# A change to a kernel

A Trainium2 kernel in raw Bass. Each change is traced through the code before it is run; then its result is given, and at the end why.

## The kernel

This version passes the check below. Parts that the changes do not touch are left out, as marked.

~~~python
from contextlib import ExitStack
import concourse.bass as bass
from concourse import mybir
P = 128
F32, F16 = mybir.dt.float32, mybir.dt.float16
I32, U32 = mybir.dt.int32, mybir.dt.uint32
ALU = mybir.AluOpType
ACT = mybir.ActivationFunctionType
AX = mybir.AxisListType
ENG = mybir.EngineType
ds = bass.ds
W_SCALE = 64.0
Y_SCALE = 16.0
INV_SCALE = 16384.0
EPS = 1e-5
FAR = 1.0e6
def ceil_div(a, b):
    return -(-a // b)
def wait_from_first(eng, sem, value):
    if not (isinstance(value, int) and value <= 0):
        eng.wait_ge(sem, value)
def build(nc, a, out):
    N, D = a["x"].shape
    E = a["src"].shape[0]
    R = a["L0_gnn_W"].shape[0]
    NX = a["L0_ffn_Wr"].shape[1]
    H = a["L0_ffn_W1"].shape[2]
    NT = ceil_div(N, P)
    LAST = N - (NT - 1) * P
    ET = ceil_div(E, P)
    EC = ceil_div(ET, P)
    KC = D // P
    HC = H // P
    UNROLL = 8
    COUNT_STEPS = ceil_div(ET + NT - 1, NT)
    GROUPS = ceil_div(ET + NT - 1, UNROLL)
    PAIRS = GROUPS * UNROLL
    PW = max(COUNT_STEPS * NT, PAIRS + UNROLL)
    PW = ceil_div(PW, UNROLL) * UNROLL
    DUMMY = NT
    ST = (2 * N) // P + NX
    assert PW <= 512 and ST % 2 == 0 and KC == 2 and NT % 2 == 1 and D == 256
    x, src, dst, typ = a["x"], a["src"], a["dst"], a["edge_type_8"]
    y_table = nc.dram_tensor("y_table", (NT * P * R, 2 * D), F16).ap()
    xn_table = nc.dram_tensor("xn_table", (NT * P, D), F32).ap()
    with ExitStack() as whole:
        def sem(name):
            return whole.enter_context(nc.semaphore(name))
        def sb(name, shape, dt, ctx=whole):
            return ctx.enter_context(nc.sbuf_tensor(name, shape, dt))
        def ps(name, ctx, shape=(P, 512), dt=F32):
            return ctx.enter_context(nc.psum_tensor(name, list(shape), dt))
# ... lines 53 to 65 left out
        def link(dve, ins):
            done_steps[0] += 1
            ins.then_inc(steps, 1)
            dve.wait_ge(steps, done_steps[0])
# ... lines 70 to 82 left out
        with ExitStack() as to2:
# ... lines 84 to 89 left out
            with ExitStack() as s1:
# ... lines 91 to 138 left out
                FULL_C = E // (P * P)
                FULL_T = E // P - FULL_C * P
                TAIL = E - (E // P) * P
                with nc.Block() as block:
                    @block.sync
                    def _(sp):
                        sp.wait_ge(pads_set, 4)
                        for t, i in ((dst_i, dst), (src_i, src), (typ_i, typ)):
                            sp.dma_start(t[:, 0:FULL_C, :], i[0:FULL_C * P * P].rearrange(
                                "(c p e) -> p c e", c=FULL_C, p=P)).then_inc(edges_loaded, 16)
                            sp.dma_start(t[0:FULL_T, FULL_C, :], i[FULL_C * P * P:(E // P) * P].rearrange(
                                "(p e) -> p e", e=P)).then_inc(edges_loaded, 16)
                            sp.dma_start(t[FULL_T:FULL_T + 1, FULL_C, 0:TAIL], i[(E // P) * P:E].rearrange(
                                "(p e) -> p e", p=1)).then_inc(edges_loaded, 16)
                        sp.dma_start(xs[:, 0:NT - 1, :], x[0:(NT - 1) * P, :].rearrange(
                            "(t p) d -> p t d", p=P)).then_inc(x_loaded, 16)
                        sp.dma_start(xs[0:LAST, NT - 1, :], x[(NT - 1) * P:N, :]).then_inc(x_loaded, 16)
                        for c in range(KC):
                            sp.dma_start(wg32[:, c, 0:R, :], a["L0_gnn_W"][:, c * P:(c + 1) * P, :].rearrange(
                                "r k o -> k r o")).then_inc(wg_loaded, 16)
                            sp.dma_start(wg32[:, c, R, :], a["L0_gnn_W_root"][c * P:(c + 1) * P, :]
                                         ).then_inc(wg_loaded, 16)
                    @block.scalar
                    def _(act):
                        GB = KC * NX
                        act.dma_start(raw[0:GB, :], a["L0_ffn_ln_g"].rearrange("e (c k) -> (e c) k", k=P)
                                      ).then_inc(params_loaded, 16)
                        act.dma_start(raw[GB:2 * GB, :], a["L0_ffn_ln_b"].rearrange("e (c k) -> (e c) k", k=P)
                                      ).then_inc(params_loaded, 16)
                        act.dma_start(raw[2 * GB:, :], a["L0_ffn_b1"].rearrange("e (c k) -> (e c) k", k=P)
                                      ).then_inc(params_loaded, 16)
                        act.dma_start(bias_row[:], a["L0_gnn_bias"].partition_broadcast(P)).then_inc(rows_loaded, 16)
                        act.dma_start(br_row[:], a["L0_ffn_br"].partition_broadcast(P)).then_inc(rows_loaded, 16)
                        act.dma_start(wr[:], a["L0_ffn_Wr"].rearrange("(c k) e -> k c e", k=P)
                                      ).then_inc(rows_loaded, 16)
                        act.wait_ge(wg_loaded, 16 * 2 * KC)
                        for c in range(KC):
                            nc.scalar.activation(wgh[:, c, :], wg32[:, c, :, :].rearrange("p r o -> p (r o)"),
                                                 ACT.Copy, scale=W_SCALE).then_inc(wgh_ready, 1)
                        act.wait_ge(var_ready, 1)
                        nc.scalar.activation(std[:], var_eps[:], ACT.Sqrt).then_inc(root_ready, 1)
                        act.wait_ge(shift_ready, 1)
                        for t in range(NT):
                            nc.scalar.activation(xs[:, t, :], xs[:, t, :], ACT.Identity, bias=shift[:, t:t + 1],
                                                 scale=rstd[:, t:t + 1])
                    @block.gpsimd
                    def _(pool):
                        pool.memset(dst_i[:, EC - 1, :], -1).then_inc(pads_set, 1)
                        pool.memset(src_i[:, EC - 1, :], 0).then_inc(pads_set, 1)
                        pool.memset(typ_i[:, EC - 1, :], 0).then_inc(pads_set, 1)
                        pool.memset(xs[:, NT - 1, :], 0.0).then_inc(pads_set, 1)
                        pool.memset(zeros_h[:], 0.0)
                        pool.memset(ones[:], 1.0).then_inc(ident_base, 1)
                        imp = dict(allow_small_or_imprecise_dtypes=True)
                        pool.iota(iota_row[:], [[1, P]], base=0, channel_multiplier=0, **imp).then_inc(consts_ready, 1)
                        pool.iota(iota_h[:], [[1, P]], base=0, channel_multiplier=0, **imp).then_inc(consts_ready, 1)
                        pool.iota(iota_col[:], [[P, NT]], base=0, channel_multiplier=1, **imp).then_inc(consts_ready, 1)
                        pool.iota(iota_pair[:], [[1, PW]], base=0, channel_multiplier=0, **imp).then_inc(consts_ready, 1)
                        pool.iota(iota_rel[:], [[1, R]], base=0, channel_multiplier=0, **imp).then_inc(consts_ready, 1)
                        pool.iota(tile_no[:], [[P, EC]], base=0, channel_multiplier=1, **imp).then_inc(consts_ready, 1)
                        pool.wait_ge(ident_base, 1)
                        pool.affine_select(out=ident[:], in_=ones[:], compare_op=ALU.is_equal, fill=0.0,
                                           base=0, pattern=[[-1, P]], channel_multiplier=1).then_inc(consts_ready, 1)
                        pool.affine_select(out=ident_h[:], in_=ones[:], compare_op=ALU.is_equal, fill=0.0,
                                           base=0, pattern=[[-1, P]], channel_multiplier=1).then_inc(consts_ready, 1)
                        pool.affine_select(out=lower[:], in_=ones[:], compare_op=ALU.is_gt, fill=0.0,
                                           base=0, pattern=[[1, P]], channel_multiplier=-1).then_inc(consts_ready, 1)
                    @block.vector
                    def _(dve):
                        V = nc.vector
# ... lines 209 to 267 left out
                    def _(pe):
                        pe.wait_ge(consts_ready, 9)
                        pe.wait_ge(params_loaded, 48)
                        nr = raw.shape[0]
                        pe.transpose(p_par[:, 0:nr], raw[:], ident[0:nr, 0:nr]).then_inc(par_turned, 1)
                        pe.wait_ge(spans_ready, 1)
                        pe.matmul(p_prefix[:, 0:EC], lower[:], span[:], start=True, stop=True)
                        pe.matmul(p_total[:, 0:EC], ones[:], span[:], start=True, stop=True).then_inc(prefix_ready, 1)
                        pe.wait_ge(hot_ready, EC)
                        for t, p in ((off_f, p_off), (dst_f, p_dst), (seg_f, p_seg), (typ_f, p_typ)):
                            for c in range(EC):
                                mm = pe.matmul(p[:, 0:PW], t[:, c, :], pair_hot[:, c, :],
                                               start=(c == 0), stop=(c == EC - 1))
                            mm.then_inc(pair_cols_ready, 1)
            with ExitStack() as s2:
                CS, NY = COUNT_STEPS, R * D // 512
# ... lines 284 to 313 left out
                with nc.Block() as block:
# ... lines 315 to 354 left out
                    def _(act):
                        def split_hi(t, par):
                            wait_from_first(act, turned, t - 1)
                            nc.scalar.activation(parts[:, par, 0, :], tile_of(xs, t), ACT.Copy).then_inc(hi_split, 1)
                        def keep_turned(t, par):
                            act.wait_ge(turned, t + 1)
                            wait_from_first(act, root_made, t - 1)
                            nc.scalar.activation(xt[:, par, :], p_turn[:, 0:2 * KC * P], ACT.Copy).then_inc(xt_ready, 1)
                        def tick(t, half, par):
                            if is_tile(t + 2):
                                split_hi(t + 2, par)
                            if is_tile(t + 1):
                                keep_turned(t + 1, 1 - par)
                            wait_from_first(act, counts_made, t - 1)
                            nc.scalar.activation(rel_now[:, par, :, :], rel_hot[:, ds(t * CS, CS), :], ACT.Copy
                                                 ).then_inc(rels_set, 1)
                            wait_from_first(act, y_stored[par], 16 * half)
                            for q in range(NY):
                                act.wait_ge(y_made, NY * t + (q + 1))
                                nc.scalar.activation(ystage[:, par, 2 * q:2 * q + 2, 0, :],
                                                     p_y[q][:, :].rearrange("p (r d) -> p r d", d=D),
                                                     ACT.Copy, scale=Y_SCALE / W_SCALE).then_inc(y_hi, 1)
                        split_hi(0, 0)
                        split_hi(1, 1)
                        keep_turned(0, 0)
                        over_tiles(act, tick)
                    @block.sync
                    def _(sp):
                        def tick(t, half, par):
                            sp.wait_ge(y_lo, NY * t + NY)
                            row = y_rows[t, :, :] if isinstance(t, int) else \
                                y_rows[ds(t, 1), :, :].rearrange("a p d -> (a p) d")
                            sp.dma_start(row, ystage[:, par, :, :, :].rearrange("p r i d -> p (r i d)")
                                         ).then_inc(y_stored[par], 16)
                        over_tiles(sp, tick)
                        sp.wait_ge(y_stored[0], 16 * ((NT + 1) // 2))
                        sp.wait_ge(y_stored[1], 16 * (NT // 2))
                    @block.vector
                    def _(dve):
                        V = nc.vector
# ... lines 395 to 428 left out
        with ExitStack() as s3:
            U = UNROLL
            PIECE = H // 2
# ... lines 432 to 452 left out
            UNITS = KC * NX
# ... lines 454 to 478 left out
            with nc.Block() as block:
                @block.sync
                def _(sp):
                    def unit(kind, i):
                        for piece in range(2):
                            wait_from_first(sp, w_lo, 2 * (i + kind * UNITS) + (piece - 1))
                            if kind == 0:
                                source = w1_src[ds(i, 1), :, piece * PIECE:(piece + 1) * PIECE].rearrange("a k h -> (a k) h")
                            else:
                                q = HC // 4
                                source = w2_src[ds(i, 1), :, piece * q:(piece + 1) * q, :].rearrange("a k q d -> (a k) q d")
                            sp.dma_start(staged(kind, piece), source).then_inc(w_loaded[piece], 16)
                    unit(0, 0)
                    with sp.Fori(1, UNITS) as i:
                        unit(0, i)
                    with sp.Fori(0, UNITS) as i:
                        unit(1, i)
                @block.gpsimd
                def _(pool):
                    def tick(g, half, par, kind, i):
                        if is_group(g):
                            pool.wait_ge(idx_set, g + 1)
                            for j in range(U):
                                if j % 2 == 0:
                                    wait_from_first(pool, summed, g * U + (j + 2 - 2 * U))
                                    pool.sem_inc(gather_clear)
                                pool.indirect_dma_start(
                                    out=gathered[:, par, j, :, :].rearrange("p i d -> p (i d)"), out_offset=None,
                                    in_=y_table[:, :], in_offset=bass.IndirectOffsetOnAxis(ap=idx_now[:, par, j:j + 1], axis=0),
                                ).then_inc(rows_in[par], 16)
                    over_groups(pool, tick)
                @block.scalar
                def _(act):
                    def set_idx(g, half, par):
                        if is_group(g):
                            wait_from_first(act, rows_in[par], 16 * U * half)
                            nc.scalar.activation(idx_now[:, par, :], row_idx[:, ds(g * U, U)], ACT.Copy).then_inc(idx_set, 1)
                    def keep_turned(g, par):
                        if is_group(g):
                            act.wait_ge(hots_turned, g + 1)
                            wait_from_first(act, inv_found, g - 1)
                            nc.scalar.activation(hot_t[:, par, :], p_hot[par][:, :], ACT.Copy).then_inc(hots_kept, 1)
                    def hot_hi(g, par):
                        if is_group(g):
                            act.wait_ge(weighed, g + 1)
                            wait_from_first(act, summed, g * U - U)
                            for j in range(U):
                                ins = nc.scalar.activation(hot_w[:, par, 0, j, :], hot[:, par, j, :], ACT.Copy,
                                                           scale=weight[:, par, j, 0:1])
                            ins.then_inc(hots_hi, 1)
                    def w_hi_part(kind, i, piece):
                        if kind is not None:
                            act.wait_ge(w_loaded[piece], 16 * (i + kind * UNITS) + 16)
                            nc.scalar.activation(w_part(kind, i, piece, 0), staged(kind, piece),
                                                 ACT.Copy, scale=W_SCALE).then_inc(w_hi, 1)
                    def tick(g, half, par, kind, i):
                        if not isinstance(g, int) or g >= 2:
                            set_idx(g, half, par)
                        w_hi_part(kind, i, 0)
                        hot_hi(g - 1, 1 - par)
                        keep_turned(g, par)
                        w_hi_part(kind, i, 1)
                    set_idx(0, 0, 0)
                    set_idx(1, 0, 1)
                    over_groups(act, tick)
# ... lines 544 to 549 left out
                            for j in range(U):
                                mm = pe.transpose(p_hot[par][:, j * P:(j + 1) * P], hot[:, par, j, :], ident_h[:])
                            mm.then_inc(hots_turned, 1)
                    def lookup(g, par):
                        if is_group(g):
                            nos = blocks(g, ENG.PE)
                            pe.wait_ge(hots_kept, g + 1)
                            wait_from_first(pe, picks_made, g - 1)
                            for j in range(U):
                                mm = pe.matmul(p_inv[par][:, j * 2 * R:(j + 1) * 2 * R], hot_t[:, par, j * P:(j + 1) * P],
                                               inv_parts[:, ds(nos[j], 1), :, :].rearrange("p a i r -> p (a i r)"),
                                               start=True, stop=True)
                            mm.then_inc(inv_found, 1)
                    def sum_pairs(g, half, par, js):
                        if is_group(g):
                            if js[0] == 0:
                                pe.wait_ge(hots_hi, g + 1)
                                pe.wait_ge(hots_lo, 4 * g + 4)
                                pe.wait_ge(rows_in[par], 16 * U * half + 16 * U)
                            for j in js:
                                wait_from_first(pe, added, g * U + (j - 3))
                                for n, (hp, yp) in enumerate(((0, 0), (0, 1), (1, 0))):
                                    mm = pe.matmul(p_sum[j % 4][:, 0:D], hot_w[:, par, hp, j, :], gathered[:, par, j, yp, :],
                                                   start=(n == 0), stop=(n == 2))
                                mm.then_inc(summed, 1)
                    def tick(g, half, par, kind, i):
                        sum_pairs(g - 2, half - 1, par, range(0, U // 2))
                        turn(g, par)
                        sum_pairs(g - 2, half - 1, par, range(U // 2, U))
                        lookup(g, par)
                    over_groups(pe, tick)
                @block.vector
                def _(dve):
                    V = nc.vector
                    def add(g, j, nos):
                        if is_group(g):
                            dve.wait_ge(summed, g * U + (j + 1))
                            wait_from_first(dve, added, g * U + j)
                            here = acc[:, ds(nos[j], 1), :].rearrange("p a d -> p (a d)")
                            V.scalar_tensor_tensor(here, p_sum[j % 4][:, 0:D], 1.0 / (Y_SCALE * INV_SCALE), here,
                                                   ALU.mult, ALU.add).then_inc(added, 1)
                    QUARTER = U // 4
                    def one_hots(g, par, quarter):
                        if is_group(g):
                            if quarter == 0:
                                wait_from_first(dve, hots_hi, g - 1)
                                wait_from_first(dve, hots_lo, 4 * g - 4)
                            at = slice(quarter * QUARTER, (quarter + 1) * QUARTER)
                            V.tensor_tensor(hot[:, par, at, :], iota_h[:].unsqueeze(1).to_broadcast([P, QUARTER, P]),
                                            dst_rel[:, ds(g * U + at.start, QUARTER)].unsqueeze(2).to_broadcast([P, QUARTER, P]),
                                            ALU.is_equal).then_inc(hots3, 1)
                    def pick(g, par):
                        if is_group(g):
                            dve.wait_ge(inv_found, g + 1)
                            wait_from_first(dve, weighed, g)
                            V.tensor_tensor(picked[:], p_inv[par][:, 0:U * 2 * R].rearrange("p (u i r) -> p u i r", u=U, r=R),
                                            rel_hot[:, ds(g * U, U), :].unsqueeze(2).to_broadcast([P, U, 2, R]),
                                            ALU.mult).then_inc(picks_made, 1)
                    def weigh(g, par):
                        if is_group(g):
                            dve.wait_ge(picks_made, g + 1)
                            V.tensor_reduce(weight[:, par, :, :], picked[:], AX.X, ALU.add).then_inc(weighed, 1)
                    def hot_lo(g, par, quarter):
                        if is_group(g):
                            if quarter == 0:
                                dve.wait_ge(weighed, g + 1)
                                wait_from_first(dve, summed, g * U - U)
                            at = slice(quarter * QUARTER, (quarter + 1) * QUARTER)
                            V.tensor_tensor(hot_w[:, par, 1, at, :], hot[:, par, at, :],
                                            weight[:, par, at, 1].unsqueeze(2).to_broadcast([P, QUARTER, P]),
                                            ALU.mult).then_inc(hots_lo, 1)
                    def w_lo_part(kind, i, piece):
                        if kind is not None:
                            dve.wait_ge(w_hi, 2 * (i + kind * UNITS) + (piece + 1))
                            V.scalar_tensor_tensor(w_part(kind, i, piece, 1), staged(kind, piece), W_SCALE,
                                                   w_part(kind, i, piece, 0), ALU.mult, ALU.subtract).then_inc(w_lo, 1)
                    def tick(g, half, par, kind, i):
                        nos = blocks(g - 2, ENG.DVE) if is_group(g - 2) else None
                        one_hots(g, par, 0)
                        add(g - 2, 0, nos)
                        pick(g - 1, 1 - par)
                        one_hots(g, par, 1)
                        add(g - 2, 1, nos)
                        weigh(g - 1, 1 - par)
                        one_hots(g, par, 2)
                        add(g - 2, 2, nos)
                        one_hots(g, par, 3)
                        for j in range(3, 7):
                            add(g - 2, j, nos)
                            hot_lo(g - 1, 1 - par, j - 3)
                            if j == 4:
                                w_lo_part(kind, i, 0)
                        add(g - 2, 7, nos)
                        w_lo_part(kind, i, 1)
                    over_groups(dve, tick)
        logits = sb("logits", [P, NT, NX], F32)
        slot_read = sb("slot_read", [P, ST], F32)
        slot_add = sb("slot_add", [P, ST], F32)
        slot_w = sb("slot_w", [P, ST], F32)
        tile_expert = sb("tile_expert", [P, ST], I32)
        b2_rows = sb("b2_rows", [P, NX, D], F32)
        b2_loaded = sem("b2_loaded")
        TG = 5
        NG = NT // TG
        assert NT == TG * NG and NG % 2 == 1 and NG >= 3
        def row_group(t, n, ap):
            return ap[ds(t * P, n * P), :].rearrange("(t p) d -> p t d", p=P)
        with ExitStack() as s4:
            x_in = sb("x_in", [P, 2, TG, D], F32, s4)
            xr = sb("xr", [P, 2, TG, D], F32, s4)
            xn = sb("xn", [P, TG, D], F32, s4)
            xr_t = sb("xr_t", [P, 2, D], F32, s4)
            stats = sb("stats4", [P, TG, 6], F32, s4)
            mv = sb("mv4", [P, TG, 2], F32, s4)
            var_eps, std, rstd = (sb(n, [P, 2, TG], F32, s4) for n in ("var_eps4", "std4", "rstd4"))
            shift = sb("shift", [P, TG], F32, s4)
            total, squares = sb("total", [P, TG], F32, s4), sb("squares", [P, TG], F32, s4)
            mean2, mean2_sq, var2 = (sb(n, [P, TG], F32, s4) for n in ("mean2", "mean2_sq", "var2"))
            squared = dst_rel[:, 0:D]
            p_turn = [ps(f"p_turn4{k}", s4) for k in range(2)]
            p_logit = [ps(f"p_logit{k}", s4) for k in range(2)]
            x_in_loaded = [sem("x_in_loaded0"), sem("x_in_loaded1")]
            x1_ready, x1_stored, xn_ready, xn_stored = sem("x1_ready"), sem("x1_stored"), sem("xn_ready"), sem("xn_stored")
            var_ready, root_ready, shift_ready = sem("var_ready4"), sem("root_ready4"), sem("shift_ready")
            xr_ready, squared_steps = sem("xr_ready"), sem("squared_steps")
            turned, kept, tile_logit, logit_kept = sem("turned4"), sem("kept4"), sem("tile_logit"), sem("logit_kept")
            with nc.Block() as block:
                @block.sync
                def _(sp):
                    def load(g):
                        par = g % 2
                        if g == NG - 1:
                            sp.dma_start(x_in[:, par, 0:TG - 1, :], row_group(g * TG, TG - 1, x)).then_inc(x_in_loaded[par], 16)
                            sp.dma_start(x_in[0:LAST, par, TG - 1, :], x[(NT - 1) * P:N, :]).then_inc(x_in_loaded[par], 16)
                        else:
                            sp.dma_start(x_in[:, par, :, :], row_group(g * TG, TG, x)).then_inc(x_in_loaded[par], 16)
                    load(0)
                    load(1)
                    sp.dma_start(b2_rows[:], a["L0_ffn_b2"].partition_broadcast(P)).then_inc(b2_loaded, 16)
                    for g in range(NG + 1):
                        if g < NG:
                            sp.wait_ge(x1_ready, g + 1)
                            if g + 2 < NG:
                                load(g + 2)
                            sp.dma_start(row_group(g * TG, TG, out), acc[:, g * TG:(g + 1) * TG, :]).then_inc(x1_stored, 16)
                        if g > 0:
                            sp.wait_ge(xn_ready, g)
                            sp.dma_start(row_group((g - 1) * TG, TG, xn_table), xn[:]).then_inc(xn_stored, 16)
                    sp.dma_start(out[NT * P:N + P, :], acc[0:N + P - NT * P, NT, :]).then_inc(x1_stored, 16)
                    sp.wait_ge(x1_stored, 16 * (NG + 1))
                    sp.wait_ge(xn_stored, 16 * NG)
                @block.vector
                def _(dve):
                    V = nc.vector
                    link(dve, V.memset(var_eps[:, 1, :], 1.0))
                    for g in range(NG + 1):
                        if g < NG:
                            nodes = acc[:, g * TG:(g + 1) * TG, :]
                            dve.wait_ge(x_in_loaded[g % 2], 16 * (g // 2) + (32 if g == NG - 1 else 16))
                            V.scalar_tensor_tensor(nodes, nodes, 0.0, x_in[:, g % 2, :, :], ALU.max, ALU.add).then_inc(x1_ready, 1)
                            dve.wait_ge(x1_ready, g + 1)
                            for t in range(TG):
                                ins = V.bn_stats(stats[:, t, :], nodes[:, t, :])
                            link(dve, ins)
                            for t in range(TG):
                                ins = V.bn_aggr(mv[:, t, :], stats[:, t, :])
                            link(dve, ins)
                            last = V.tensor_scalar(var_eps[:, 0, :], mv[:, :, 1], EPS, None, ALU.add)
                        if g > 0:
                            dve.wait_ge(squared_steps, TG * g)
                            wait_from_first(dve, xn_ready, g - 1)
                            link(dve, V.tensor_scalar(mean2[:], total[:], 1.0 / D, None, ALU.mult))
                            link(dve, V.tensor_tensor(mean2_sq[:], mean2[:], mean2[:], ALU.mult))
                            link(dve, V.scalar_tensor_tensor(var2[:], squares[:], 1.0 / D, mean2_sq[:], ALU.mult, ALU.subtract))
                            last = V.tensor_scalar(var_eps[:, 1, :], var2[:], EPS, None, ALU.add)
                        last.then_inc(var_ready, 1)
                        dve.wait_ge(root_ready, g + 1)
                        inverse_of_root(dve, rstd, std, var_eps)
                        if g < NG:
                            V.scalar_tensor_tensor(shift[:], mv[:, :, 0], -1.0, rstd[:, 0, :], ALU.mult, ALU.mult).then_inc(shift_ready, 1)
                        if g > 0:
                            wait_from_first(dve, xn_stored, 16 * (g - 1))
                            for t in range(TG):
                                ins = V.tensor_scalar(xn[:, t, :], xr[:, (g - 1) % 2, t, :], mean2[:, t:t + 1],
                                                      rstd[:, 1, t:t + 1], ALU.subtract, ALU.mult)
                            ins.then_inc(xn_ready, 1)
                            dve.wait_ge(tile_logit, TG * g)
                            V.tensor_tensor(logits[:, (g - 1) * TG:g * TG, :],
                                            p_logit[(g - 1) % 2][:, 0:TG * NX].rearrange("p (t e) -> p t e", e=NX),
                                            br_row[:].unsqueeze(1).to_broadcast([P, TG, NX]), ALU.add).then_inc(logit_kept, 1)
                @block.scalar
                def _(act):
                    EARLY = 2
                    def keep(g, t):
                        act.wait_ge(turned, TG * g + (t + 1))
                        if t < 2:
                            wait_from_first(act, tile_logit, TG * g)
                        else:
                            act.wait_ge(tile_logit, TG * g + (t - 1))
                        nc.scalar.activation(xr_t[:, t % 2, :], p_turn[t % 2][:, 0:D], ACT.Copy).then_inc(kept, 1)
                    for g in range(NG + 1):
                        act.wait_ge(var_ready, g + 1)
                        nc.scalar.activation(std[:], var_eps[:], ACT.Sqrt).then_inc(root_ready, 1)
                        if g > 0:
                            for t in range(EARLY, TG):
                                keep(g - 1, t)
                        if g == NG:
                            break
                        act.wait_ge(shift_ready, g + 1)
                        for t in range(TG):
                            nc.scalar.activation(xr[:, g % 2, t, :], acc[:, g * TG + t, :], ACT.Identity, bias=shift[:, t:t + 1],
                                                 scale=rstd[:, 0, t:t + 1], accum_out=total[:, t:t + 1]).then_inc(xr_ready, 1)
                        for t in range(TG):
                            act.wait_ge(xr_ready, TG * g + (t + 1))
                            wait_from_first(act, squared_steps, TG * g + t)
                            nc.scalar.activation(squared, xr[:, g % 2, t, :], ACT.Square,
                                                 accum_out=squares[:, t:t + 1]).then_inc(squared_steps, 1)
                            if t < EARLY:
                                keep(g, t)
                @block.tensor
                def _(pe):
                    pe.wait_ge(rows_loaded, 48)
                    for g in range(NG):
                        def turn(t):
                            pe.wait_ge(xr_ready, TG * g + (t + 1))
                            if t < 2:
                                wait_from_first(pe, kept, TG * g)
                            else:
                                pe.wait_ge(kept, TG * g + (t - 1))
                            for c in range(KC):
                                mm = pe.transpose(p_turn[t % 2][:, c * P:(c + 1) * P], xr[:, g % 2, t, c * P:(c + 1) * P], ident[:])
                            mm.then_inc(turned, 1)
                        wait_from_first(pe, logit_kept, g - 1)
                        turn(0)
                        for t in range(TG):
                            if t + 1 < TG:
                                turn(t + 1)
                            pe.wait_ge(kept, TG * g + (t + 1))
                            for c in range(KC):
                                mm = pe.matmul(p_logit[g % 2][:, t * NX:(t + 1) * NX], xr_t[:, t % 2, c * P:(c + 1) * P],
                                               wr[:, c, :], start=(c == 0), stop=(c == KC - 1))
                            mm.then_inc(tile_logit, 1)
        with ExitStack() as s4b:
            def arr(name, shape, dt=F32):
                return sb(name, [P] + list(shape), dt, s4b)
            iota_e, iota_slot = arr("iota_e", [NX]), arr("iota_slot", [ST])
            hot_k = arr("hot_k", [2, NT, NX])
            top = [arr(f"top{k}", [NT]) for k in range(2)]
            lower_than, cand, rest = (arr(n, [NT, NX]) for n in ("lower_than", "cand", "rest"))
            which, gap, ratio, one_more = (arr(n, [NT]) for n in ("which", "gap", "ratio", "one_more"))
            wk = arr("wk", [2, NT])
            valid, far, tok1 = (arr(n, [NT]) for n in ("valid", "far", "tok1"))
            chosen, both, scan0, scan1, place = (arr(n, [NT, NX]) for n in ("chosen", "both", "scan0", "scan1", "place"))
            fill, tiles_f, begin_e, end_e, base_e = (arr(n, [NX]) for n in ("fill", "tiles_f", "begin_e", "end_e", "base_e"))
            fill_i, tiles_i = arr("fill_i", [NX], I32), arr("tiles_i", [NX], I32)
            where, place_k = arr("where", [2, NT]), arr("place_k", [2, NT, NX])
            where_i, tile_i = arr("where_i", [2, NT], I32), arr("tile_i", [2, NT], I32)
            slot_tile, slot_row = arr("slot_tile", [2, NT]), arr("slot_row", [2, NT])
            ended, expert_f = arr("ended", [ST, NX]), arr("expert_f", [ST])
            row_hot, tile_hot = arr("row_hot", [2, TG, P]), arr("tile_hot", [2, TG, ST])
            tile_vals = arr("tile_vals", [2, TG, 2, ST])
            trash, unused = arr("trash", [1]), arr("unused", [ST])
            p_rank, p_tot, p_slot = ps("p_rank", s4b), ps("p_tot", s4b), ps("p_slot", s4b)
            iotas_ready, gap_ready, ratio_ready = sem("iotas_ready"), sem("gap_ready"), sem("ratio_ready")
            chosen_ready, ranks_ready = sem("chosen_ready"), sem("ranks_ready")
            tile_hots, token_vals, weight_vals, vals_used = (
                sem(n) for n in ("tile_hots", "token_vals", "weight_vals", "vals_used"))
            with nc.Block() as block:
                @block.gpsimd
                def _(pool):
                    imp = dict(allow_small_or_imprecise_dtypes=True)
                    pool.iota(iota_e[:], [[1, NX]], base=0, channel_multiplier=0, **imp).then_inc(iotas_ready, 1)
                    pool.iota(iota_slot[:], [[1, ST]], base=0, channel_multiplier=0, **imp).then_inc(iotas_ready, 1)
                    pool.iota(trash[:], [[0, 1]], base=N + 1, channel_multiplier=1, **imp).then_inc(iotas_ready, 1)
                    for u in range(2 * NG):
                        k, tiles = u % 2, slice(u // 2 * TG, (u // 2 + 1) * TG)
                        pool.wait_ge(tile_hots, u + 1)
                        pool.tensor_tensor(tile_vals[:, k, :, 0, :], tile_hot[:, k, :, :],
                                           tok1[:, tiles].unsqueeze(2).to_broadcast([P, TG, ST]),
                                           ALU.mult).then_inc(token_vals, 1)
                @block.scalar
                def _(act):
                    act.wait_ge(gap_ready, 1)
                    nc.scalar.activation(ratio[:], gap[:], ACT.Exp).then_inc(ratio_ready, 1)
                @block.tensor
                def _(pe):
                    pe.wait_ge(chosen_ready, 1)
                    flat = chosen[:].rearrange("p t e -> p (t e)")
                    pe.matmul(p_rank[:, 0:NT * NX], lower[:], flat, start=True, stop=True)
                    pe.matmul(p_tot[:, 0:NT * NX], ones[:], flat, start=True, stop=True).then_inc(ranks_ready, 1)
                    for u in range(2 * NG):
                        pe.wait_ge(token_vals, u + 1)
                        pe.wait_ge(weight_vals, u + 1)
                        for t in range(TG):
                            mm = pe.matmul(p_slot[:, 0:2 * ST], row_hot[:, u % 2, t, :],
                                           tile_vals[:, u % 2, t, :, :].rearrange("p a s -> p (a s)"),
                                           start=(u + t == 0), stop=(u == 2 * NG - 1 and t == TG - 1))
                        mm.then_inc(vals_used, 1)
                @block.vector
                def _(dve):
                    V = nc.vector
                    grid = [P, NT, NX]
                    def per_tile(ap):
                        return ap.unsqueeze(2).to_broadcast(grid)
                    def per_expert(ap):
                        return ap.unsqueeze(1).to_broadcast(grid)
                    dve.wait_ge(iotas_ready, 3)
                    for k, source in enumerate((logits, rest)):
                        link(dve, V.tensor_reduce(top[k][:], source[:], AX.X, ALU.max))
                        link(dve, V.tensor_tensor(lower_than[:], source[:], per_tile(top[k][:]), ALU.is_lt))
                        link(dve, V.scalar_tensor_tensor(cand[:], lower_than[:], 99.0, per_expert(iota_e[:]), ALU.mult, ALU.add))
                        link(dve, V.tensor_reduce(which[:], cand[:], AX.X, ALU.min))
                        link(dve, V.tensor_tensor(hot_k[:, k, :, :], per_expert(iota_e[:]), per_tile(which[:]), ALU.is_equal))
                        if k == 0:
                            link(dve, V.scalar_tensor_tensor(rest[:], hot_k[:, 0, :, :], -1.0e30, logits[:], ALU.mult, ALU.add))
                    V.tensor_tensor(gap[:], top[1][:], top[0][:], ALU.subtract).then_inc(gap_ready, 1)
                    V.tensor_scalar(valid[:], iota_col[:], float(N), None, ALU.is_lt)
                    V.tensor_scalar(far[:], iota_col[:], float(N), FAR, ALU.is_ge, ALU.mult)
                    V.tensor_scalar(tok1[:], iota_col[:], 1.0, None, ALU.add)
                    link(dve, V.tensor_tensor(both[:], hot_k[:, 0, :, :], hot_k[:, 1, :, :], ALU.add))
                    V.tensor_tensor(chosen[:], both[:], per_tile(valid[:]), ALU.mult).then_inc(chosen_ready, 1)
                    dve.wait_ge(ratio_ready, 1)
                    link(dve, V.tensor_scalar(one_more[:], ratio[:], 1.0, None, ALU.add))
                    link(dve, V.reciprocal(wk[:, 0, :], one_more[:]))
                    link(dve, V.tensor_tensor(wk[:, 1, :], wk[:, 0, :], ratio[:], ALU.mult))
                    dve.wait_ge(ranks_ready, 1)
                    link(dve, V.tensor_copy(scan0[:], p_tot[:, 0:NT * NX].rearrange("p (t e) -> p t e", e=NX)))
                    old, new, shift = scan0, scan1, 1
                    while shift < NT:
                        V.tensor_copy(new[:, 0:shift, :], old[:, 0:shift, :])
                        link(dve, V.tensor_tensor(new[:, shift:, :], old[:, shift:, :], old[:, 0:NT - shift, :], ALU.add))
                        old, new, shift = new, old, 2 * shift
                    link(dve, V.tensor_scalar(fill[:], old[:, NT - 1, :], float(P - 1), None, ALU.add))
                    link(dve, V.tensor_copy(fill_i[:], fill[:]))
                    link(dve, V.tensor_scalar(tiles_i[:], fill_i[:], 7, None, ALU.arith_shift_right))
                    link(dve, V.tensor_copy(tiles_f[:], tiles_i[:]))
                    link(dve, V.memset(begin_e[:, 0:1], 0.0))
                    for e in range(1, NX):
                        link(dve, V.tensor_tensor(begin_e[:, e:e + 1], begin_e[:, e - 1:e], tiles_f[:, e - 1:e], ALU.add))
                    V.tensor_scalar(base_e[:], begin_e[:], float(P), None, ALU.mult)
                    link(dve, V.tensor_tensor(end_e[:], begin_e[:], tiles_f[:], ALU.add))
                    link(dve, V.tensor_tensor(ended[:], end_e[:].unsqueeze(1).to_broadcast([P, ST, NX]),
                                              iota_slot[:].unsqueeze(2).to_broadcast([P, ST, NX]), ALU.is_le))
                    link(dve, V.tensor_reduce(expert_f[:], ended[:], AX.X, ALU.add))
                    link(dve, V.tensor_scalar(expert_f[:], expert_f[:], float(NX - 1), None, ALU.min))
                    V.tensor_copy(tile_expert[:], expert_f[:])
                    link(dve, V.tensor_tensor(new[:], old[:], p_tot[:, 0:NT * NX].rearrange("p (t e) -> p t e", e=NX), ALU.subtract))
                    link(dve, V.tensor_tensor(place[:], new[:], p_rank[:, 0:NT * NX].rearrange("p (t e) -> p t e", e=NX), ALU.add))
                    link(dve, V.tensor_tensor(place[:], place[:], per_expert(base_e[:]), ALU.add))
                    link(dve, V.tensor_tensor(place_k[:], place[:].unsqueeze(1).to_broadcast([P, 2, NT, NX]), hot_k[:], ALU.mult))
                    link(dve, V.tensor_reduce(where[:], place_k[:], AX.X, ALU.add))
                    link(dve, V.tensor_copy(where_i[:], where[:]))
                    link(dve, V.tensor_scalar(tile_i[:], where_i[:], 7, None, ALU.arith_shift_right))
                    link(dve, V.tensor_copy(slot_tile[:], tile_i[:]))
                    link(dve, V.scalar_tensor_tensor(slot_row[:], slot_tile[:], -float(P), where[:], ALU.mult, ALU.add))
                    link(dve, V.tensor_tensor(slot_tile[:], slot_tile[:], far[:].unsqueeze(1).to_broadcast([P, 2, NT]), ALU.add))
                    for u in range(2 * NG):
                        k, tiles = u % 2, slice(u // 2 * TG, (u // 2 + 1) * TG)
                        wait_from_first(dve, vals_used, u - 1)
                        V.tensor_tensor(tile_hot[:, k, :, :], iota_slot[:].unsqueeze(1).to_broadcast([P, TG, ST]),
                                        slot_tile[:, k, tiles].unsqueeze(2).to_broadcast([P, TG, ST]),
                                        ALU.is_equal).then_inc(tile_hots, 1)
                        V.tensor_tensor(row_hot[:, k, :, :], iota_row[:].unsqueeze(1).to_broadcast([P, TG, P]),
                                        slot_row[:, k, tiles].unsqueeze(2).to_broadcast([P, TG, P]), ALU.is_equal)
                        dve.wait_ge(tile_hots, u + 1)
                        V.tensor_tensor(tile_vals[:, k, :, 1, :], tile_hot[:, k, :, :],
                                        wk[:, k, tiles].unsqueeze(2).to_broadcast([P, TG, ST]), ALU.mult).then_inc(weight_vals, 1)
                    dve.wait_ge(vals_used, 2 * NG)
                    V.tensor_scalar(slot_read[:], p_slot[:, 0:ST], -1.0, 0.0, ALU.add, ALU.max)
                    link(dve, V.tensor_scalar(unused[:], p_slot[:, 0:ST], 0.0, trash[:, 0:1], ALU.is_equal, ALU.mult))
                    V.scalar_tensor_tensor(slot_add[:], p_slot[:, 0:ST], -1.0, unused[:], ALU.add, ALU.add)
                    V.tensor_copy(slot_w[:], p_slot[:, ST:2 * ST])
        with ExitStack() as s5:
            HALF = HC // 2
            SU = 4
            assert (ST - 4) % SU == 0
            rows = sb("rows", [P, 2, D], F32, s5)
            xe = sb("xe", [P, KC, P], F32, s5)
            xe_h = sb("xe_h", [P, 2, KC, P], F16, s5)
            xe_l = sb("xe_l", [P, 2, KC, P], F16, s5)
            h32 = sb("h32", [P, 2, HALF * P], F32, s5)
            h_h = sb("h_h", [P, 2, H], F16, s5)
            h_l = sb("h_l", [P, 2, H], F16, s5)
            y_lo = sb("y_lo", [P, D], F32, s5)
            y0 = sb("y0", [P, D], F32, s5)
            y = sb("y", [P, 2, D], F32, s5)
            read_now = sb("read_now", [P, 2], U32, s5)
            add_now = sb("add_now", [P, 2], U32, s5)
            p_x = ps("p_x", s5)
            p_h = [ps(f"p_h{k}", s5) for k in range(2)]
            p_y = [ps(f"p_y5{k}", s5) for k in range(2)]
            read_set, add_set, issue_clear = sem("read_set"), sem("add_set"), sem("issue_clear")
            rows_in = [sem("slot_rows_in0"), sem("slot_rows_in1")]
            y_added = [sem("y_added0"), sem("y_added1")]
            turned, xe_made, xe_hi, xe_ready = sem("turned5"), sem("xe_made"), sem("xe_hi"), sem("xe_ready")
            hidden_made, gelu_done, h_hi, h_ready = sem("hidden_made"), sem("gelu_done"), sem("h_hi"), sem("h_ready")
            y_lo_made = sem("y_lo_made")
            y_made, y_part, y_ready = sem("y_made5"), sem("y_part"), sem("y_ready")
            w1h_f, w1l_f = (w[:].rearrange("p a h -> p (a h)") for w in (w1h, w1l))
            w2_f = w2[:].rearrange("p a q i d -> p (a q i d)")
            def experts_of(engine, lo, n):
                return nc.values_load_multi_w_load_instructions(
                    tile_expert[0:1, ds(lo, n)], engines=(engine,), min_val=0, max_val=NX - 1,
                    skip_runtime_bounds_check_because="clamped on chip")[1]
            def exists(s):
                return not isinstance(s, int) or 0 <= s < ST
            def over_slots(eng, tick):
                def unit(s, half, n):
                    for u in range(n):
                        tick(s + u, half + u // 2, u % 2, n, u)
                unit(0, 0, 2)
                with eng.Fori(0, (ST - 4) // SU) as i:
                    unit(SU * i + 2, (SU // 2) * i + 1, SU)
                unit(ST - 2, ST // 2 - 1, 2)
            def over_tiles5(eng, engine, tick, lo, n):
                def with_experts(s, half, par, size, u):
                    if u == 0:
                        first, end = s + lo, s + lo + size + n - 1
                        if isinstance(s, int):
                            held[0] = [None] * max(0, -first) + list(experts_of(
                                engine, max(0, first), min(end, ST) - max(0, first))) + [None] * max(0, end - ST)
                        else:
                            held[0] = experts_of(engine, first, size + n - 1)
                    tick(s, half, par, *held[0][u:u + n])
                held = [None]
                over_slots(eng, with_experts)
            with nc.Block() as block:
                @block.gpsimd
                def _(pool):
                    def gather(s, half, par):
                        if exists(s):
                            pool.wait_ge(read_set, s + 1)
                            wait_from_first(pool, turned, s - 1)
                            pool.sem_inc(issue_clear)
                            pool.indirect_dma_start(
                                out=rows[:, par, :], out_offset=None, in_=xn_table[:, :],
                                in_offset=bass.IndirectOffsetOnAxis(ap=read_now[:, par:par + 1], axis=0),
                            ).then_inc(rows_in[par], 16)
                    def add_out(s, half, par):
                        if exists(s):
                            pool.wait_ge(add_set, s + 1)
                            pool.wait_ge(y_ready, s + 1)
                            if not (isinstance(s, int) and s == 0):
                                pool.wait_ge(y_added[1 - par], 16 * (half + par))
                            pool.sem_inc(issue_clear)
                            pool.indirect_dma_start(
                                out=out[:, :], out_offset=bass.IndirectOffsetOnAxis(ap=add_now[:, par:par + 1], axis=0),
                                in_=y[:, par, :], in_offset=None, compute_op=ALU.add,
                            ).then_inc(y_added[par], 16)
                    def tick(s, half, par, size, u):
                        gather(s + 2, half + 1, par)
                        add_out(s - 2, half - 1, par)
                    gather(0, 0, 0)
                    gather(1, 0, 1)
                    over_slots(pool, tick)
                    add_out(ST - 2, (ST - 2) // 2, (ST - 2) % 2)
                    add_out(ST - 1, (ST - 1) // 2, (ST - 1) % 2)
                    pool.wait_ge(y_added[0], 16 * (ST // 2))
                    pool.wait_ge(y_added[1], 16 * (ST // 2))
                @block.scalar
                def _(act):
                    def set_read(s, half, par):
                        if exists(s):
                            wait_from_first(act, rows_in[par], 16 * half)
                            nc.scalar.activation(read_now[:, par:par + 1], slot_read[:, ds(s, 1)], ACT.Copy).then_inc(read_set, 1)
                    def set_add(s, half, par):
                        if exists(s):
                            wait_from_first(act, y_added[par], 16 * half)
                            nc.scalar.activation(add_now[:, par:par + 1], slot_add[:, ds(s, 1)], ACT.Copy).then_inc(add_set, 1)
                    def x_hi(s, par):
                        if exists(s):
                            act.wait_ge(xe_made, KC * s + KC)
                            nc.scalar.activation(xe_h[:, par, :, :], xe[:], ACT.Copy).then_inc(xe_hi, 1)
                    def tick(s, half, par, expert):
                        set_read(s + 2, half + 1, par)
                        set_add(s - 2, half - 1, par)
                        for k in range(2):
                            act.wait_ge(hidden_made, 2 * s + (k + 1))
                            wait_from_first(act, h_ready, 2 * s - (1 - k))
                            for q in range(HALF):
                                ins = nc.scalar.activation(
                                    h32[:, k, q * P:(q + 1) * P], p_h[k][:, q * P:(q + 1) * P], ACT.Gelu,
                                    bias=params[:, ds(expert * HC + (B10 + k * HALF + q), 1)], scale=1.0 / W_SCALE)
                            ins.then_inc(gelu_done, 1)
                            if k == 0:
                                x_hi(s + 1, 1 - par)
                            act.wait_ge(gelu_done, 2 * s + (k + 1))
                            wait_from_first(act, y_made, s - 1)
                            nc.scalar.activation(h_h[:, par, k * HALF * P:(k + 1) * HALF * P], h32[:, k, :], ACT.Copy).then_inc(h_hi, 1)
                    set_read(0, 0, 0)
                    set_read(1, 0, 1)
                    x_hi(0, 0)
                    over_tiles5(act, ENG.Activation, tick, 0, 1)
                    set_add(ST - 2, (ST - 2) // 2, (ST - 2) % 2)
                    set_add(ST - 1, (ST - 1) // 2, (ST - 1) % 2)
                @block.tensor
                def _(pe):
                    def turn(s, half, par):
                        if exists(s):
                            pe.wait_ge(rows_in[par], 16 * half + 16)
                            for c in range(KC):
                                mm = pe.transpose(p_x[:, c * P:(c + 1) * P], rows[:, par, c * P:(c + 1) * P], ident[:])
                            mm.then_inc(turned, 1)
                    def up(s, par, expert, hc):
                        k, q = divmod(hc, HALF)
                        if hc == 0:
# ... lines 1056 to 1091 left out
                def _(dve):
                    V = nc.vector
# ... lines 1094 to 1134 left out
def kernel(**inputs):
# ... lines 1136 to 1140 left out
    for name, value in inputs.items():
        value = np.ascontiguousarray(value)
        arrays[f"in_{name}"] = value
        aps[name] = nc.dram_tensor(f"in_{name}", value.shape, mybir.dt.from_np(value.dtype), kind="ExternalInput").ap()
    n, d = inputs["x"].shape
    out = nc.dram_tensor("out_0", (n + P, d), F32, kind="ExternalOutput").ap()
# ... lines 1147 to 1150 left out
~~~

## The check

Each version is built for the chip and then run in the instruction-level simulator with its race detector on. The run must end, and the outputs must be finite and agree with the reference within bounds. A version can fail by a data race, a semaphore race, a deadlock, NaN or inf, wrong values, a read of memory that it has not written, or a refusal by the build. The simulator fills memory that was never written with NaN and refuses most reads of bytes that still belong to an earlier tile.

## Change 1, to the kernel above

~~~diff
--- before.py
+++ after.py
@@ -696,8 +696,6 @@
                             sp.wait_ge(xn_ready, g)
                             sp.dma_start(row_group((g - 1) * TG, TG, xn_table), xn[:]).then_inc(xn_stored, 16)
                     sp.dma_start(out[NT * P:N + P, :], acc[0:N + P - NT * P, NT, :]).then_inc(x1_stored, 16)
-                    sp.wait_ge(x1_stored, 16 * (NG + 1))
-                    sp.wait_ge(xn_stored, 16 * NG)
                 @block.vector
                 def _(dve):
                     V = nc.vector
@@ -815,6 +813,10 @@
             tile_hots, token_vals, weight_vals, vals_used = (
                 sem(n) for n in ("tile_hots", "token_vals", "weight_vals", "vals_used"))
             with nc.Block() as block:
+                @block.sync
+                def _(sp):
+                    sp.wait_ge(x1_stored, 16 * (NG + 1))
+                    sp.wait_ge(xn_stored, 16 * NG)
                 @block.gpsimd
                 def _(pool):
                     imp = dict(allow_small_or_imprecise_dtypes=True)
@@ -903,6 +905,7 @@
                     link(dve, V.tensor_copy(slot_tile[:], tile_i[:]))
                     link(dve, V.scalar_tensor_tensor(slot_row[:], slot_tile[:], -float(P), where[:], ALU.mult, ALU.add))
                     link(dve, V.tensor_tensor(slot_tile[:], slot_tile[:], far[:].unsqueeze(1).to_broadcast([P, 2, NT]), ALU.add))
+                    dve.wait_ge(xn_stored, 16 * NG)
                     for u in range(2 * NG):
                         k, tiles = u % 2, slice(u // 2 * TG, (u // 2 + 1) * TG)
                         wait_from_first(dve, vals_used, u - 1)
~~~

### Trace

1. The diff, hunk by hunk.
- Hunk 1: the s4 sync program loses its last waits, `x1_stored >= 16 * (NG + 1)` and `xn_stored >= 16 * NG`.
- Hunk 2: the s4b block gains a sync program with those two waits.
- Hunk 3: DVE in s4b gains `dve.wait_ge(xn_stored, 16 * NG)` before the `u` loop.
- No shape, index or PSUM bank changes. The data concerned are `xn`, `acc`, `out`, `xn_table` and the s4b arrays laid over s4.

2. Counts. `x1_stored` gets NG group stores plus the tail store, so 16*(NG+1). `xn_stored` gets one store for each g = 1..NG, so 16*NG. With NG = 7 these are 128 and 112. Both semaphores are made by `sem`, which enters `whole`, so they survive s4. All their increments are issued before sync leaves the s4 block. The waits can be met and close no cycle: no store depends on s4b.

3. Can a partial sum meet the xn wait? A DMA semaphore proves landing only at its full count, per the Trainium skill's page "DMA: Bandwidth & Descriptors". The new thresholds are the full totals, so every participating engine has posted. Earlier xn stores are serialised by `wait_from_first(dve, xn_stored, 16 * (g - 1))`.

4. What may still be in flight when s4 ends? The last `xn` store, some `out` stores from `acc`, and `b2_rows`. The last is in an outer tensor, and its completion already had no wait in the s4 block. The `x_in` loads are finished: DVE waited for them at each g, 32 more on the last. `xr` is read only by compute, all inside the block.

5. Does s4b write `acc` or `out`? Its printed writes go to its own arrays, `tile_expert`, `slot_read`, `slot_add` and `slot_w`; none is `acc` or `out`. The late reads of `acc` are harmless there.

6. Does s4b overwrite `xn` while the store reads it? With s4 and s4b starting at the same base: `x_in` is 2*5*256*4 = 10240 bytes, `xr` the same, so `xn` lies at 20480..25600. NT and NX are not printed, so this needs plausible sizes. NT is 5 times an odd number. For NX = 8 and NT = 35, ST = 76.

7. s4b running ends for that case, padding left out: iota_e 32, iota_slot 336, hot_k 2576, top 2856, lower_than/cand/rest 6216, which..one_more 6776, wk 7056, valid/far/tok1 7476, chosen..place 13076, five NX arrays 13236, two integer ones 13300, where 13580, place_k 15820, where_i/tile_i 16380, slot_tile/slot_row 16940, ended 19372, expert_f 19676. All are below 20480 with 804 bytes over, room for modest padding. `row_hot` takes 19676..24796 and `tile_hot` 24796..27836; these meet `xn`. `tile_vals` ends at 33916.

8. Who writes those first? `tile_hot` and `row_hot` are written by DVE inside the loop, after the new wait. Pool writes `tile_vals` after `pool.wait_ge(tile_hots, u + 1)`, and that increment comes from a DVE instruction behind the wait. The chain reaches Pool.

9. `trash` is written early by Pool with no such wait. At NT = 35 it is at 33916, above 25600. At NT = 25, ST = 56, padding left out, the prefix is 14196, `row_hot` ends at 19316, `tile_hot` at 21556, `tile_vals` at 26036, so `trash` is again past `xn`. At NT = 15, ST = 36, the arrays up to `tile_vals` end at 18156, below `xn`. At NT = 45 the prefix would be about 25156 and `ended` would land on `xn` before the wait; that size needs some 46 KiB of `acc` alone beside the weights, so it looks unlikely but the printed lines do not exclude it.

10. Later readers. s5 gathers `xn_table` and does accumulate-writes to `out` from Pool. The new sync program must finish before the s4b block ends, and s5's block follows it, the same block-end ordering that the old placement used. s5 tensors over `xn` are covered likewise. Both the `out` stores and `xn_table` have landed by then.

11. Neighbours of the DVE wait: before it come the `slot_tile` link steps and after it `wait_from_first(dve, vals_used, u - 1)`. PE waits for `token_vals` and `weight_vals`, so it is only delayed. Sync waits on DMA alone, hence no cycle.

12. Weighing: the riskiest access is the first write of `row_hot`/`tile_hot` over `xn`, closed by `dve.wait_ge(xn_stored, 16 * NG)`. What remains is the unprinted size, where an early array might touch `xn`. The forecast is a pass.

Verdict before the run: it passes the check (chance of passing: 84 in 100).

### Result

The version passed the check.

## Why change 1 passed

A near version failed with a data race:

~~~text
RaceCondition: Single-core race (core 0)
WRITE(tile_hot) without proper synchronization with prior op READ(xn) that updates xn_stored to 80, but this WRITE only waited on xn_stored >= 64. The prior op is SDMA packets on HWDGE queue of SP (qSPDynamicHW) engines 0,1,2,3,4,5,6,7,8,9,10,11,12,13,14,15 (#120 on engine 0).
Prior Instruction I-6057 :  SP DMACopy wait:S[xn_ready]>=5 out=[dt.float32@xn_table_set+655360:[[256, 128], [32768, 5], [1, 256]]] in=[dt.float32@xn_set:[[1280, 128], [256, 5], [1, 256]]] queue=qSPDynamicHW mode=Copy oob_is_err=True cce_op=AluOpType.bypass single_packet=False ant_dge_precooked=True  update:S[xn_stored]+=16
[cut]
~~~

From that version to this one:

~~~diff
--- before.py
+++ after.py
@@ -906,4 +906,5 @@
                     link(dve, V.scalar_tensor_tensor(slot_row[:], slot_tile[:], -float(P), where[:], ALU.mult, ALU.add))
                     link(dve, V.tensor_tensor(slot_tile[:], slot_tile[:], far[:].unsqueeze(1).to_broadcast([P, 2, NT]), ALU.add))
+                    dve.wait_ge(xn_stored, 16 * NG)
                     for u in range(2 * NG):
                         k, tiles = u % 2, slice(u // 2 * TG, (u // 2 + 1) * TG)
~~~

The change lets the last store out of `xn` run on into s4b, whose arrays lie over the freed s4 space. The near version's message names the pair: `WRITE(tile_hot)` against the SP copy's `READ(xn)`, which brings `xn_stored` to 80, while the write had waited only for 64. So 16 * NG = 80, NG = 5 and NT = 25. The 64 is DVE's last wait in s4, `wait_from_first(dve, xn_stored, 16 * (g - 1))` at g = 5.

The one line that differs, `dve.wait_ge(xn_stored, 16 * NG)`, stands before the first write of `tile_hot` and asks for the full 80. Pool's `tile_vals` is behind it through `pool.wait_ge(tile_hots, u + 1)`. The moved sync waits cannot do this work, for they hold only SP while DVE runs. In the original kernel the same wait stood inside the s4 block, before s4b began.

The rule is in the message, and the Trainium skill's page on DMA agrees: only the full increment shows that a transfer has finished. The DVE writes before the wait are safe by layout: with NX = 8 and ST = 56 (likely, not printed) their arrays come, padding left out, to 14196 bytes, well below `xn` at 20480.

On a chip. No chip run of this version is shown, and a pass in the simulator leaves that open.

The trace in hindsight. The forecast was right. Steps 6 to 8 decided it: the overlay of `xn`, and the wait ahead of the first `tile_hot` write. The "NG = 7" of step 2 was an example; the message gives NG = 5, so the thresholds are 96 and 80. Step 9's NT = 25 case is the real one and recounts, padding left out: prefix 14196, `row_hot` to 19316, `tile_hot` to 21556, so `tile_hot` meets `xn` and `row_hot` does not, under the assumed NX = 8, ST = 56 and common base. The result settles step 9's doubt about NT = 45. Steps 6, 7 and 9 rested on guessed sizes, and step 10 on block-end ordering that no printed line states.

To carry over. When a DMA's completion wait moves from the end of one block into the next, find which new tensors lie over the DMA's source, and check that each engine writing them first waits, directly or through a chain, for the full count.
